# A change to a kernel

A Trainium2 kernel in Tile. Each change is traced through the code before it is run; then its result is given, and at the end why.

## The inputs

From the reference program:

~~~python
kernel_name = 'mk_flamingo_gated_d2_seqx_r8_d89b05'
~~~

The reference program's inputs, by name, type and shape:

~~~text
x: float32 [16, 64, 256]
ctx_2048: float32 [16, 64, 256]
mask_BxS2_ik0: int32 [16, 64]
g_xattn: float32 [2]
g_ffn: float32 [2]
L0_xattn_Wq: float32 [256, 256]
L0_xattn_bq: float32 [256]
L0_xattn_Wk: float32 [256, 256]
L0_xattn_bk: float32 [256]
L0_xattn_Wv: float32 [256, 256]
L0_xattn_bv: float32 [256]
L0_xattn_Wo: float32 [256, 256]
L0_xattn_bo: float32 [256]
L0_xattn_ln_gamma: float32 [256]
L0_xattn_ln_beta: float32 [256]
L0_xattn_residual_scale: float32 []
L0_ffn_rw1: float32 [256, 128]
L0_ffn_rw2: float32 [128, 8]
L0_ffn_w1: float32 [8, 256, 1024]
L0_ffn_b1: float32 [8, 1024]
L0_ffn_w2: float32 [8, 1024, 256]
L0_ffn_b2: float32 [8, 256]
L1_ffn_gate_weight: float32 [64, 256]
L1_ffn_inv_mapping: int32 [8, 8]
L1_ffn_mask_up_W: float32 [8, 256, 8]
L1_ffn_gate_W: float32 [8, 176, 256]
L1_ffn_gate_qa: float32 [8, 8, 8, 256]
L1_ffn_gate_qb: float32 [8, 8, 176, 8]
L1_ffn_gate_scale: float32 [8, 176]
L1_ffn_up_W: float32 [8, 176, 256]
L1_ffn_up_qa: float32 [8, 8, 8, 256]
L1_ffn_up_qb: float32 [8, 8, 176, 8]
L1_ffn_up_scale: float32 [8, 176]
L1_ffn_down_W: float32 [8, 256, 176]
L1_ffn_down_qa: float32 [8, 8, 8, 176]
L1_ffn_down_qb: float32 [8, 8, 256, 8]
L1_ffn_down_scale: float32 [8, 256]
L1_ffn_sh_gate_W: float32 [352, 256]
L1_ffn_sh_up_W: float32 [352, 256]
L1_ffn_sh_down_W: float32 [256, 352]
~~~

## The kernel

This version passes the check below. Parts that the changes do not touch are left out, as marked.

~~~python
from contextlib import ExitStack
import numpy as np
import concourse.bass as bass
import concourse.tile as tile
from concourse import mybir
from concourse.bass import ts
from concourse.masks import make_identity
from concourse._compat import with_exitstack
F32 = mybir.dt.float32
I32 = mybir.dt.int32
AF = mybir.ActivationFunctionType
ALU = mybir.AluOpType
AX = mybir.AxisListType
PSUM = bass.MemoryType.PSUM
DRAM = bass.MemoryType.DRAM
P = 128
B, S, H = 16, 64, 256
NT = B * S
NJ = NT // P
NB = NT // 512
NH, HD = 16, 16
HP = NH // 2
E0, I0 = 8, 1024
NM = I0 // P
# ... lines 25 to 32 left out
INORDER = {mybir.EngineType.PE, mybir.EngineType.DVE, mybir.EngineType.Activation}
WA_G, WA_U, WA_A, WA_QG, WA_QU, WA_N = 0, 352, 704, 960, 1136, 1312
WD_D, WD_A, WD_N = 0, 512, 640
WS_N = 2 * I1 + H
I2 = I1 - P
IB = 64 + I2
X_G, X_U, X_B, X_A, X_H = 0, 128, 256, 368, 496
X_Q, X_QB, X_N = 992, 1120, 1232
D_1, D_A1, D_2, D_A2, D_N = 0, 256, 320, 576, 640
# ... lines 42 to 47 stand in the diff
        self.short = short
        self.ntl = 20 if short else E0 + 2 * NT // P
        self.nfirst = 14 if short else E0 + NT // P
        self.more = self.ntl - E0
        self.groups = [(0, 2), (2, 4), (4, 6), (6, 8)] if short else [(0, 4), (4, 8)]
        self.tag = "s" if short else "g"
@with_exitstack
def flamingo(ctx: ExitStack, tc: tile.TileContext, a, out):
    nc = tc.nc
    flag = ctx.enter_context(tc.tile_pool(name="flag", bufs=1))
    wrong = flag.tile([P, 1], I32, tag="wrong", name="wrong")
    network(tc, a, out, Plan(True), wrong)
    again = nc.values_load(wrong[0:1, 0:1], min_val=0, max_val=1)
# ... lines 61 to 63 left out
def network(ctx: ExitStack, tc: tile.TileContext, a, out, plan, wrong):
    nc = tc.nc
    v, g, s, pe = nc.vector, nc.gpsimd, nc.scalar, nc.tensor
    const = ctx.enter_context(tc.tile_pool(name="const", bufs=1))
    per = ctx.enter_context(tc.tile_pool(name="per", bufs=1))
    sm = ctx.enter_context(tc.tile_pool(name="sm", bufs=3))
    ps_mm = ctx.enter_context(tc.tile_pool(name="ps_mm", bufs=4, space=PSUM))
    ps_o = ctx.enter_context(tc.tile_pool(name="ps_o", bufs=2, space=PSUM))
    ps_x = ctx.enter_context(tc.tile_pool(name="ps_x", bufs=1, space=PSUM))
    def mm():
        return ps_mm.tile([P, 512], F32, tag="mm", name="mm")
    def po():
        return ps_o.tile([P, 512], F32, tag="po", name="po")
    rt = ctx.enter_context(tc.tile_pool(name="rt", bufs=1))
    dram = ctx.enter_context(tc.tile_pool(name="dram", bufs=1, space=DRAM))
    front = ctx.enter_context(ExitStack())
    x = [per.tile([P, H], F32, tag=f"x{j}", name=f"x{j}") for j in range(NJ)]
    wa = front.enter_context(tc.tile_pool(name="wa", bufs=1))
# ... lines 82 to 105 left out
    ident = const.tile([P, P], F32, tag="ident", name="ident")
# ... lines 107 to 111 left out
    ones = const.tile([P, P], F32, tag="ones", name="ones")
# ... lines 113 to 115 left out
    m8, rev8, iota, umask = cst[:, 0:8], cst[:, 8:16], cst[:, 16:17], cst[:, 17:81]
# ... lines 117 to 122 left out
    tgx0, tgx1, tgf0, tgf1 = (tg[:, i : i + 1] for i in range(4))
    rs = const.tile([P, 1], F32, tag="rs", name="rs")
    v.tensor_scalar(rs, sc[:, 0:1], 0.0, 0.3, ALU.max, ALU.min)
    kept = tc.keep_in_program_order
# ... lines 127 to 142 left out
    def layernorm_parts(dsts, srcs, local=False):
# ... lines 144 to 146 left out
        for i, src in enumerate(srcs):
            st = sm.tile([P, 6], F32, tag="st", name="st")
# ... lines 149 to 158 left out
    def transposed(dst, tiles, keep=False):
        n = len(tiles)
        for c in range(2):
            p = mm()
            for i, t in enumerate(tiles):
                ins = pe.transpose(p[:, ts(i, P)], t[:, ts(c, P)], ident)
# ... lines 165 to 169 left out
    xs = dram.tile([E0 * CAP + P, HX], F32, tag="xs", name="xs")
    ys = dram.tile([2 * NT + plan.ntl * P, H], F32, tag="ys", name="ys")
# ... lines 172 to 176 left out
    low = rt.tile([P, 2 * E0, 2 * E0], F32, tag="low", name="low")
    thr = rt.tile([P, 8], F32, tag="thr", name="thr")
    eidx = rt.tile([P, 2 * E0], F32, tag="eidx", name="eidx")
    erow = rt.tile([P, E0], F32, tag="erow", name="erow")
    til = rt.tile([P, plan.more], F32, tag="til", name="til")
    spare = rt.tile([P, plan.ntl], F32, tag="spare", name="spare")
# ... lines 183 to 196 left out
    masks = rt.tile([P, NJ, 2, E0], F32, tag="masks", name="masks")
# ... lines 198 to 200 left out
    upto = rt.tile([P, len(plan.groups), E0], F32, tag="upto", name="upto")
    puts = []
    mk = rt.tile([P, NJ, 2], F32, tag="mk", name="mk")
    own = rt.tile([P, len(plan.groups), 2, E0], F32, tag="own", name="own")
    bad = rt.tile([P, 1], F32, tag="bad", name="bad")
    srow = rt.tile([P, NJ, 2], I32, tag="srow", name="srow")
    fr = front.enter_context(tc.tile_pool(name="fr", bufs=1))
    xna = fr.tile([P, 2, NJ, HX], F32, tag="xna", name="xna")
    xn0 = [[xna[:, k, j] for j in range(NJ)] for k in range(2)]
    def router(q):
        j0, j1 = plan.groups[q]
        js, nj = slice(j0, j1), j1 - j0
        def t4(n, *shape):
            return fr.tile([P, *(shape or (nj, E0))], F32, tag=f"{n}{nj}", name=n)
        def col(t):
            return t.unsqueeze(2).to_broadcast([P, nj, E0])
# ... lines 217 to 237 left out
        for k in range(2):
# ... lines 239 to 244 left out
            v.tensor_tensor(mask, eq, col(zz), ALU.is_equal)
            if k == 0:
                v.copy_predicated(left, mask.bitcast(I32), low1.unsqueeze(1).to_broadcast([P, nj, E0]))
        m2 = t4("m2")
        v.tensor_tensor(m2, masks[:, js, 0, :], masks[:, js, 1, :], ALU.add)
        v.tensor_reduce(own[:, q], masks[:, js].rearrange("p j k e -> p k e j"), AX.X, ALU.add)
        yield
        pe.matmul(pk, tri, m2, start=True, stop=False)
        if q:
            pe.matmul(pk, ones, upto[:, q - 1].unsqueeze(1).to_broadcast([P, nj, E0]), start=False, stop=False)
        for d in range(1, nj):
            pe.matmul(pk[:, d:nj, :], ones, m2[:, 0 : nj - d, :], start=False, stop=d == nj - 1)
        at = t4("at")
        v.scalar_tensor_tensor(at, pk, float(1 - P), erow.unsqueeze(1).to_broadcast([P, nj, E0]), ALU.add, ALU.add)
        ww = t4("ww", nj, 2, E0)
        v.tensor_tensor(ww, masks[:, js], at.unsqueeze(2).to_broadcast([P, nj, 2, E0]), ALU.mult)
        sf = t4("sf", nj, 2)
        v.tensor_reduce(sf, ww, AX.X, ALU.add)
        v.tensor_copy(srow[:, js], sf)
        v.tensor_tensor(upto[:, q], own[:, q, 0], own[:, q, 1], ALU.add)
        if q:
            v.tensor_tensor(upto[:, q], upto[:, q], upto[:, q - 1], ALU.add)
        def send(j, k):
            put = g.indirect_dma_start(
                out=xs,
                out_offset=bass.IndirectOffsetOnAxis(ap=srow[:, j, k : k + 1], axis=0),
                in_=xn0[k][j],
                in_offset=None,
            )
            if plan.short:
                kept(put)
            tc.declare_no_dep(put.ins, group="put" + plan.tag, reason="rows of their own")
            tc.add_to_no_dep_group("put" + plan.tag, put.ins)
        for j in range(j0, j1):
            for k in range(2):
                puts.append((send, j, k))
        yield
    def router_weights():
        d, z = fr.tile([P, NJ, E0], F32, tag="rd", name="rd"), fr.tile([P, NJ, 2], F32, tag="rz", name="rz")
        v.tensor_tensor(d, lg, top[:, :, 0].unsqueeze(2).to_broadcast([P, NJ, E0]), ALU.subtract)
        v.tensor_tensor(z, top, top[:, :, 0].unsqueeze(2).to_broadcast([P, NJ, 2]), ALU.subtract)
        s.activation(d, d, AF.Exp)
        s.activation(z, z, AF.Exp)
        zz = fr.tile([P, NJ], F32, tag="rzz", name="rzz")
# ... lines 289 to 294 stand in the diff
        rows = wa.tile([P, 3, H], F32, tag="rows", name="rows")
        for i in range(3):
            nc.sync.dma_start(rows[:, i, :], a["rows"][i : i + 1, :].to_broadcast([P, H]))
        mi = wa.tile([P, B], I32, tag="mi", name="mi")
        nc.sync.dma_start(mi, a["maskT"])
        mf = wa.tile([P, B], F32, tag="mf", name="mf")
        v.tensor_copy(mf, mi)
        att = wa.tile([P, B], F32, tag="att", name="att")
        v.tensor_scalar(att, mf, 0.5, None, ALU.is_gt)
        nb = wa.tile([P, B], F32, tag="nb", name="nb")
        v.tensor_scalar(nb, att, -1.0, 50.0, ALU.add, ALU.mult)
        zero = wa.tile([P, 4 * HX], F32, tag="zero", name="zero")
        g.memset(zero, 0.0)
        fills = [(xs[r : r + 4 * P], 4 * HX) for r in range(0, E0 * CAP, 4 * P)] + [(xs[E0 * CAP :], HX)]
        if plan.short:
            fills += [(ys[r : r + 4 * P], 4 * H) for r in range(0, 2 * NT, 4 * P)]
        def zeros(n=None):
            for d, w in fills[:n]:
                kept(nc.sync.dma_start(d.rearrange("(p i) d -> p (i d)", p=P), zero[:, :w]))
            del fills[:n]
        def general():
            def clean(dst, src, n):
                fin = tmp.tile([P, 512], F32, tag="fin", name="fin")[:, :n]
                lo = tmp.tile([P, 512], F32, tag="lo", name="lo")[:, :n]
                hi = tmp.tile([P, 512], F32, tag="hi", name="hi")[:, :n]
                v.tensor_scalar(fin, src, 0.0, 0.0, ALU.mult, ALU.is_equal)
                v.tensor_scalar(lo, src, 0.0, -LIM, ALU.min, ALU.max)
                v.tensor_scalar(hi, src, 0.0, LIM, ALU.max, ALU.min)
                v.tensor_tensor(dst, lo, hi, ALU.add)
                v.copy_predicated(dst, fin.bitcast(I32), src)
            zeros()
            router_constants()
            for q in range(NB):
                js = range(4 * q, 4 * q + 4)
                tok = ts(q, 512)
                atT = wk.tile([P, 2, 512], F32, tag="atT", name="atT")
                for c in range(2):
                    clean(atT[:, c, :], ctxT[:, c, tok], 512)
                kT = wk.tile([P, 2, 512], F32, tag="kT", name="kT")
                for i in range(2):
                    p = mm()
                    for k in range(2):
                        pe.matmul(p, wts["WkT"][:, k, ts(i, P)], atT[:, k, :], start=k == 0, stop=k == 1)
                    raw = tmp.tile([P, 512], F32, tag="raw", name="raw")
# ... lines 339 to 369 left out
                hts = []
                xns = [tmp.tile([P, H], F32, tag="xn", name="xn", bufs=4) for j in js]
                layernorm(xns, [x[j] for j in js])
                for xn in xns:
                    ht = wk.tile([P, H], F32, tag="ht", name="ht", bufs=4)
# ... lines 375 to 386 left out
                def scores(jj):
# ... lines 388 to 396 left out
                    for b2 in range(2):
# ... lines 398 to 409 left out
                        lo = tmp.tile([P, 512], F32, tag="slo", name="slo")
# ... lines 411 to 413 left out
                        ex = tmp.tile([P, HP, S], F32, tag="ex", name="ex", bufs=4)
# ... lines 415 to 473 left out
        def short():
# ... lines 475 to 548 left out
                exs[j] = ex = tmp.tile([P, 2, 512], F32, tag="ex", name="ex", bufs=3)
# ... lines 550 to 562 left out
            def attend(j):
                ex = exs.pop(j).rearrange("p b (h q) -> p b h q", q=S)
# ... lines 565 to 578 left out
                v.tensor_tensor(
                    cx.rearrange("p (h d) -> p h d", d=HD),
                    pav[:, :, 0:HD],
                    z.unsqueeze(2).to_broadcast([P, NH, HD]),
                    ALU.mult,
                )
            def turned(j):
                cts[j] = cxT = tmp.tile([P, 2, P], F32, tag="cxT", name="cxT")
                p = mm()
                cx = cxs.pop(j)
                for c in range(2):
                    pe.transpose(p[:, ts(c, P)], cx[:, ts(c, P)], ident)
                s.copy(cxT.rearrange("p c t -> p (c t)"), p[:, :H])
            def result(j):
                cxT = cts.pop(j)
                pd = po()[:, :H]
                pe.matmul(pd, ones[0:1, :], rows[0:1, 0, :], start=True, stop=False)
                for k in range(2):
                    pe.matmul(pd, cxT[:, k, :], wts["WoT"][:, k, :], start=False, stop=k == 1)
                st6 = sm.tile([P, 6], F32, tag="st", name="st")
# ... lines 599 to 603 left out
                d2 = tmp.tile([P, H], F32, tag="d2", name="d2")
                v.scalar_tensor_tensor(d2, pd, dmv[:, j, 0:1], tgg, ALU.subtract, ALU.mult)
                v.scalar_tensor_tensor(x[j], d2, r, x[j], ALU.mult, ALU.add)
            for q in range(NB):
                Vs[q] = V = wk.tile([P, 8, HP, 2, 17], F32, tag="V", name="V")
# ... lines 609 to 615 left out
            queries_of(0)
            cleared(0)
            spread(0)
            cleared(1)
            normed_of(1)
            keys_of(1)
            values_of(1)
            queries_of(1)
# ... lines 624 to 644 stand in the diff
                        scores(j)
                    if j == NJ:
                        spreads.close()
                    if j > 1:
                        turned(j - 2)
                    if 0 < j <= NJ:
                        attend(j - 1)
                    go(before.get(j, ()))
# ... lines 653 to 659 stand in the diff
            v.tensor_scalar(okd, dmv[:, :, 1], 1.0e30, None, ALU.is_lt)
            v.tensor_tensor(okk, okk, okd, ALU.add)
            v.tensor_reduce(bad, okk, AX.X, ALU.add)
            v.tensor_scalar(bad, bad, -1.0, 16.0, ALU.mult, ALU.add)
        if plan.short:
# ... lines 665 to 675 stand in the diff
        vs[q] = t = ck.tile([P, 8, HP, 34], F32, tag="V", name="V", bufs=1)
        nc.sync.dma_start(t, a["v1"][:, ts(q, 8)])
    kb = ck.tile([P, 2, 8, 2 * P], F32, tag="kb", name="kb", bufs=1)
    def cleared_keys(c):
        g.memset(kb[:, c], 0.0)
    def keys(j):
        for h in range(8):
            r = ts(h, HD)
            nc.sync.dma_start(
                kb[r, :, h, :],
                a["ctxT"].rearrange("(c p) t -> p c t", p=P)[r, :, j * P : (j + 2) * P],
            )
    yks = {}
    def outputs(q):
        for k in range(2):
            yks[q, k] = yk = ct.tile([P, 4, H], F32, tag=f"yk{k}", name=f"yk{k}", bufs=1)
            r = NT * k + 512 * q
            nc.sync.dma_start(yk, ys[r : r + 512, :].rearrange("(j p) d -> p j d", p=P))
    def normed(j, n=1):
        t = [ct.tile([P, H], F32, tag="xn", name="xn", bufs=5) for i in range(n)]
        xns.update(enumerate(t, j))
        return layernorm_parts(t, x[j : j + n])
    def attention_inputs(q):
        work = []
        for j in range(4 * q, 4 * q + 4):
            for k in range(2):
                ins = v.scalar_tensor_tensor(x[j], yks[q, k][:, j % 4, :], mg[:, j, k : k + 1], x[j], ALU.mult, ALU.add)
                if j > 3 and k == 0:
                    kept(ins)
            work.append(normed(j))
            next(work[-1])
            if len(work) > 1:
                next(work[-2], None)
        next(work[-1], None)
    def turned(j, dst):
        p = mm()
        xn = xns.pop(j)
        for c in range(2):
            pe.transpose(p[:, ts(c, P)], xn[:, ts(c, P)], ident)
        s.copy(dst, p[:, :H].rearrange("p (c t) -> p c t", c=2))
# ... lines 716 to 736 left out
        exs[j] = ex = ct.tile([P, NH, S], F32, tag="ex", name="ex", bufs=3)
# ... lines 738 to 809 left out
    def gate(q):
        def big(n, w=E1):
            return gr.tile([P, 4, w], F32, tag=n, name=n)
        def col(t, w, k):
            return t.unsqueeze(2).to_broadcast([P, w, k])
# ... lines 815 to 831 left out
        v.tensor_tensor(wdn, pe64, rest[:, :, 0:E1], ALU.subtract)
        yield
        p = mm()
        for i in range(4):
            pe.transpose(p[:E1, ts(i, P)], wdn[:, i, :], ident)
        wT = gr.tile([E1, 512], F32, tag="wT", name="wT", bufs=1)
        s.copy(wT, p[:E1, :])
        yield
        pf = po()
# ... lines 841 to 845 left out
        fk = fl.rearrange("p j (f k) -> p (j f) k", k=K1)
        sl = gr.tile([P, 4 * F1], F32, tag=f"scl{q}", name=f"scl{q}")
        v.tensor_reduce(sl, fk, AX.X, ALU.add)
# ... lines 849 to 851 left out
        v.tensor_scalar(so, fl, 0.0, -1.0e9, ALU.is_equal, ALU.mult)
        v.tensor_tensor(so, so, fl, ALU.add)
        z = sm.tile([P, 4 * F1], F32, tag="z32", name="z32")
        v.tensor_reduce(z, sk, AX.X, ALU.max)
        v.tensor_tensor(sk, sk, col(z, 4 * F1, K1), ALU.subtract)
        s.activation(so, so, AF.Exp)
        yield
        v.tensor_reduce(z, sk, AX.X, ALU.add)
        v.reciprocal(z, z)
        v.tensor_tensor(sk, sk, col(z, 4 * F1, K1), ALU.mult)
        yield
        p = mm()
        for i in range(4):
            pe.transpose(p[:E1, ts(i, P)], so[:, i, :], ident)
        t = gr.tile([P, 512], F32, tag=f"sT{q}", name=f"sT{q}")
        for i in range(2):
            s.copy(t[E1 * i : E1 * i + E1], p[:E1, :])
# ... lines 869 to 1070 stand in the diff
            attention_inputs(0)
            turn(t - 1)
            fetch(t + 2)
            queries(0)
            queries(1)
            u = up(t + 1)
            next(u)
            scores(0)
            next(u)
            d = down(t)
            next(d)
            weighted(0)
            scores(1)
            keys(2)
            both(d)
            fetch(t + 3)
            queries(2)
            folded(0, 0)
            u = up(t + 2)
            next(u)
# ... lines 1091 to 1094 left out
            next(u)
            attend(0, 1)
            queries(3)
            d = down(t + 1)
            next(d)
# ... lines 1100 to 1102 left out
            both(d)
            attend(1, 0)
            folded(1, 1)
            u = up(t + 3)
            next(u)
# ... lines 1108 to 1110 left out
            next(u)
            attend(2, 0)
            folded(2, 1)
            d = down(t + 2)
            next(d)
            attend(2, 1)
            folded(3, 0)
            both(d)
            attend(3, 0)
            folded(3, 1)
            for j in range(3):
                gate_inputs(j)
            attend(3, 1)
            d = down(t + 3)
            next(d)
            for j in range(3):
                logits(j)
# ... lines 1128 to 1133 stand in the diff
        hp = st.enter_context(tc.tile_pool(name="gh", bufs=5, side="right", reuse_waits="tile"))
        steps = [(q, f) for q in range(NB) for f in range(F1)]
        acc = [wk.tile([P, H], F32, tag=f"acc{j}", name=f"acc{j}") for j in range(NJ)]
        wxs = [wk.tile([P, X_N], F32, tag=f"wx{i}", name=f"wx{i}") for i in range(3)]
        for t in wxs:
            for o in (X_B, X_H + X_B, X_QB):
                g.memset(t[:, o + I2 : o + 64], 0.0)
        packs = {}
        def weights(n):
            q, f = steps[n]
            wx = wxs[n % 3]
            src = a["wx"][f]
            dst = wx[:, : 2 * X_H].rearrange("p (k c) -> p k c", k=2)
            for at, o, ob in ((WA_G, X_G, X_B), (WA_U, X_U, X_B + 64)):
                t = src[:, at : at + 2 * I1].rearrange("p (k i) -> p k i", k=2)
                nc.sync.dma_start(dst[:, :, o : o + P], t[:, :, :P])
                nc.sync.dma_start(dst[:, :, ob : ob + I2], t[:, :, P:])
            nc.sync.dma_start(dst[:, :, X_A:], src[:, WA_A:WA_QG].rearrange("p (k i) -> p k i", k=2))
            for h, at, ob in ((slice(0, KR), WA_QG, X_QB), (slice(KR, P), WA_QU, X_QB + 64)):
                nc.sync.dma_start(wx[h, X_Q:X_QB], src[h, at : at + P])
                nc.sync.dma_start(wx[:, ob : ob + I2], src[:, at + P : at + I1])
            wd = wp.tile([P, D_N], F32, tag="wd", name="wd", bufs=5)
            src = a["wd"][f]
            for o, at, w in ((0, WD_D, H), (D_A1, WD_A, KR)):
                nc.sync.dma_start(wd[:IC, o : o + w], src[:, at : at + w])
                nc.sync.dma_start(wd[IC:, o : o + w], src[: P - IC, at + w : at + 2 * w])
                nc.sync.dma_start(wd[64:IB, D_2 + o : D_2 + o + w], src[P - IC :, at + w : at + 2 * w])
            nc.sync.dma_start(wd[:KR, D_2:D_A2], a["wb"][f, :, :H])
            wm = wp.tile([P, P], F32, tag="wm", name="wm")
            for c in range(2):
                nc.sync.dma_start(wm[E1 * c : E1 * c + E1], a["wb"][f, :, H + c * P : H + c * P + P])
            ws = wp.tile([P, WS_N], F32, tag="ws", name="ws")
            nc.sync.dma_start(ws, a["ws"][f : f + 1, :].to_broadcast([P, WS_N]))
            for h, o in ((slice(0, KR), 0), (slice(KR, P), I1)):
                g.tensor_tensor(wx[h, X_Q:X_QB], wx[h, X_Q:X_QB], ws[h, o : o + P], ALU.mult)
                ob = X_QB + 64 * (o > 0)
                g.tensor_tensor(wx[:, ob : ob + I2], wx[:, ob : ob + I2], ws[:, o + P : o + I1], ALU.mult)
            g.tensor_tensor(wd[:KR, D_2:D_A2], wd[:KR, D_2:D_A2], ws[:KR, 2 * I1 :], ALU.mult)
            packs[n] = wx, wd, wm
        def shared(q):
            sh = wk.tile([P, 3, 512], F32, tag="sh", name="sh")
            for n, (i0, w) in enumerate(SH):
                pg, pu = mm(), mm()
# ... lines 1177 to 1201 left out
        def inputs(n):
# ... lines 1203 to 1206 left out
            for c in range(2):
                h = slice(E1 * c, E1 * c + E1)
                ins = pe.matmul(p[:, c, :], wm[h, :], sT[q][h, :], start=True, stop=True)
# ... lines 1210 to 1212 left out
        def up(n):
            wx, wd, wm = packs[n]
            wr, xe = wrs[n], xes.pop(n)
            def part(p, o, w):
                for k in range(2):
                    pe.matmul(p[:w], wx[:, k * X_H + o : k * X_H + o + w], xe[:, k, :], start=k == 0, stop=False)
            pa = mm()
            for k in range(2):
                o = k * X_H + X_A
                pe.matmul(pa, wx[:, o : o + P], xe[:, k, :], start=k == 0, stop=k == 1)
            aw = hp.tile([P, 512], F32, tag="aw", name="aw", bufs=2)
            v.tensor_tensor(aw, pa, wr, ALU.mult)
            pg, pu, pb = mm(), mm(), mm()
            part(pg, X_G, P)
            part(pu, X_U, P)
            part(pb, X_B, IB)
            for p, h in ((pg, slice(0, KR)), (pu, slice(KR, P))):
                kept(pe.matmul(p, wx[h, X_Q:X_QB], aw[h, :], start=False, stop=True))
            if n + 1 < len(steps) and steps[n + 1][0] == steps[n][0]:
                inputs(n + 1)
            kept(pe.matmul(pb[:IB], wx[:, X_QB:], aw, start=False, stop=True))
            h1s[n] = h1 = hp.tile([P, 512], F32, tag="h1", name="h1")
            d2s[n] = d2 = hp.tile([P, 512], F32, tag="d2", name="d2")
            s.activation(h1, pg, AF.Silu)
            v.tensor_tensor(h1, pu, h1, ALU.mult)
            s.activation(d2[64:IB], pb[:I2], AF.Silu)
            v.tensor_tensor(d2[64:IB], pb[64:IB], d2[64:IB], ALU.mult)
        def low(ns):
# ... lines 1241 to 1250 left out
        def down(n):
            q, f = steps[n]
            wd = packs.pop(n)[1]
            h1, d2 = h1s.pop(n), d2s.pop(n)
            for i in range(4):
                j = 4 * q + i
                p = po()
                pe.matmul(p[:, :H], h1[:, ts(i, P)], wd[:, D_1:D_A1], start=True, stop=False)
                pe.matmul(p[:, :H], d2[:IB, ts(i, P)], wd[:IB, D_2:D_A2], start=False, stop=True)
                o = i * F1 + f
                v.scalar_tensor_tensor(acc[j], p[:, :H], scl[q][:, o : o + 1], acc[j], ALU.mult, ALU.add)
                if f == F1 - 1:
                    v.scalar_tensor_tensor(x[j], acc[j], tgf1, x[j], ALU.mult, ALU.add)
                    store(j, x[j])
# ... lines 1265 to 1275 left out
        between = {
# ... lines 1277 to 1289 left out
        with tc.manual_schedule(engines=INORDER):
# ... lines 1291 to 1334 left out
def _arrays(i):
    perm = np.array([(2 * hp + q) * HD + d for q in range(2) for hp in range(HP) for d in range(HD)])
    tok = np.ascontiguousarray
    ctx = i["ctx_2048"]
# ... lines 1339 to 1414 left out
~~~

## The check

Each version is built for the chip and then run in the instruction-level simulator with its race detector on. The run must end, and the outputs must be finite and agree with the reference within bounds. A version can fail by a data race, a semaphore race, a deadlock, NaN or inf, wrong values, a read of memory that it has not written, or a refusal by the build. The simulator fills memory that was never written with NaN and refuses most reads of bytes that still belong to an earlier tile. Tile gives a tile its slot at its first write; tiles of one tag take their slots in the order in which the code first writes them, while other ready work may be reordered; a deadlock over slots is found when the kernel is built.

## Change 1, to the kernel above

~~~diff
--- before.py
+++ after.py
@@ -42,6 +42,7 @@
 CAP = NT + P
 FW = 4
 XG = 10
+EARLY = 3
 HX = H + 1
 class Plan:
     def __init__(self, short):
@@ -289,6 +290,35 @@
         v.tensor_reduce(zz, d, AX.X, ALU.add)
         v.reciprocal(zz, zz)
         v.tensor_tensor(mk, z, zz.unsqueeze(2).to_broadcast([P, NJ, 2]), ALU.mult)
+    tiles, later = {}, []
+    mg = rt.tile([P, NJ, 2], F32, tag="mg", name="mg")
+    if plan.short:
+        perm = rt.tile([P, E0], I32, tag="perm", name="perm")
+        prow = rt.tile([P, E0], I32, tag="prow", name="prow")
+        eix = rt.tile([P, EARLY], I32, tag="eix", name="eix")
+        turn8 = rt.tile([E0, E0], F32, tag="turn8", name="turn8")
+        full = rt.tile([P, 1], F32, tag="full", name="full")
+    def ranked():
+        def t8(n, *shape):
+            return fr.tile([P, *shape, E0], F32, tag=n, name=n)
+        p = po()[:, :E0]
+        pe.matmul(p, ones, upto[:, 1], start=True, stop=True)
+        key, enough, rank, which = t8("key"), t8("enough"), t8("rank"), t8("which")
+        over = t8("over", E0)
+        v.scalar_tensor_tensor(key, p, float(E0), rev8, ALU.mult, ALU.add)
+        e3 = [P, E0, E0]
+        v.tensor_tensor(over, key.unsqueeze(1).to_broadcast(e3), key.unsqueeze(2).to_broadcast(e3), ALU.is_gt)
+        v.tensor_reduce(rank, over, AX.X, ALU.add)
+        i8 = eidx[:, :E0]
+        v.tensor_tensor(over, rank.unsqueeze(1).to_broadcast(e3), i8.unsqueeze(2).to_broadcast(e3), ALU.is_equal)
+        v.tensor_tensor(over, over, i8.unsqueeze(1).to_broadcast(e3), ALU.mult)
+        v.tensor_reduce(which, over, AX.X, ALU.add)
+        v.tensor_scalar(eix, which[:, :EARLY], float(CAP), iota, ALU.mult, ALU.add)
+        v.tensor_copy(perm, which)
+        v.tensor_scalar(prow, which, float(CAP), None, ALU.mult)
+        v.tensor_scalar(turn8, rank[:E0, :], iota[:E0, :], None, ALU.is_equal)
+        v.tensor_scalar(enough, key, 8.0 * (P - 1), None, ALU.is_ge)
+        v.tensor_reduce(full, enough, AX.X, ALU.add)
     with ExitStack() as st:
         wk = st.enter_context(tc.tile_pool(name="wk", bufs=2))
         tmp = st.enter_context(tc.tile_pool(name="tmp", bufs=2))
@@ -624,21 +654,32 @@
             spread(1)
             zeros()
             r = [router(i) for i in range(len(plan.groups))]
+            def early():
+                for t in range(EARLY):
+                    tiles[t] = xg = rt.tile([P, HX], F32, tag=f"xg{t}", name=f"xg{t}")
+                    kept(
+                        g.indirect_dma_start(
+                            out=xg,
+                            out_offset=None,
+                            in_=xs,
+                            in_offset=bass.IndirectOffsetOnAxis(ap=eix[:, t : t + 1], axis=0),
+                        )
+                    )
             def send(n):
                 for put, *jk in puts[:n]:
                     put(*jk)
                 del puts[:n]
-            before = {5: [0], 6: [0], 7: [0, (2,), 1], 8: [1]}
-            behind = {
-                3: [0], 5: [0, 1], 7: [1, (1,), 2, (1,)],
-                9: [1, (2,), 2, 2, 3, (2,), 2, 2, (4,), 3, 3, 3, 3, (4,)],
-            }
+            before = {5: [0], 7: [1, (2,)], 8: [1, ranked, (2,)]}
+            behind = {3: [0], 4: [0], 5: [0, 1], 6: [0, 1], 7: [1, 2, (2,)], 8: [2, (2,)], 9: [2, 3, early]}
             def go(pieces):
                 for i in pieces:
                     if isinstance(i, tuple):
                         send(*i)
+                    elif callable(i):
+                        i()
                     else:
                         next(r[i])
+            later.append(go)
             with tc.manual_schedule(engines={mybir.EngineType.PE}):
                 for j in range(NJ + 2):
                     if j < NJ:
@@ -653,7 +694,6 @@
                     if j > 1:
                         result(j - 2)
                     go(behind.get(j, ()))
-            router_weights()
             okk = wa.tile([P, 8], F32, tag="okk", name="okk")
             v.tensor_scalar(okk, kq, 1.0e30, None, ALU.is_lt)
             okd = wa.tile([P, NJ], F32, tag="okd", name="okd")
@@ -665,11 +705,255 @@
             short()
         else:
             general()
+    moe = ctx.enter_context(ExitStack())
+    if moe:
+        st = moe
+        fw = st.enter_context(tc.tile_pool(name="fw", bufs=FW, side="right", reuse_waits="tile"))
+        wk = st.enter_context(tc.tile_pool(name="fk", bufs=1, side="right"))
+        hp = st.enter_context(tc.tile_pool(name="fh", bufs=2, side="right"))
+        tmp = st.enter_context(tc.tile_pool(name="ft", bufs=3, side="right"))
+        def fk(n, *shape, dt=F32):
+            return wk.tile([P, *shape], dt, tag=n, name=n)
+        cnt, act = fk("cnt", 2, 2, E0), fk("act", 2, E0)
+        eti, xrow = fk("eti", plan.more, dt=I32), fk("xrow", plan.more, dt=I32)
+        coef = fk("coef", NJ, 2, E0)
+        def tables():
+            pc = po()[:, : 4 * E0].rearrange("p (h k e) -> p h k e", h=2, e=E0)
+            n = len(plan.groups)
+            for q in range(n // 2):
+                pe.matmul(pc[:, 0], ones, own[:, q], start=q == 0, stop=q == n // 2 - 1)
+            for q in range(n):
+                pe.matmul(pc[:, 1], ones, own[:, q], start=q == 0, stop=q == n - 1)
+            v.tensor_copy(cnt, pc)
+            v.tensor_scalar(act, cnt[:, 1], 0.5, None, ALU.is_gt)
+            n = fk("n", 2, E0)
+            v.tensor_tensor(n, cnt[:, :, 0], cnt[:, :, 1], ALU.add)
+            ge = fk("ge", 2, E0, 8)
+            v.tensor_tensor(
+                ge,
+                n.unsqueeze(3).to_broadcast([P, 2, E0, 8]),
+                thr.unsqueeze(1).unsqueeze(1).to_broadcast([P, 2, E0, 8]),
+                ALU.is_ge,
+            )
+            nt = fk("nt", 2, E0)
+            v.tensor_reduce(nt, ge, AX.X, ALU.add)
+            v.tensor_tensor(nt[:, 1], nt[:, 1], nt[:, 0], ALU.subtract)
+            ntf = nt.rearrange("p h e -> p (h e)")
+            lo = fk("lo", 2 * E0, 2 * E0)
+            v.tensor_tensor(lo, ntf.unsqueeze(1).to_broadcast([P, 2 * E0, 2 * E0]), low, ALU.mult)
+            t0 = fk("t0", 2 * E0)
+            v.tensor_reduce(t0, lo, AX.X, ALU.add)
+            row0 = fk("row0", 2, E0)
+            v.tensor_copy(row0[:, 0], erow)
+            v.scalar_tensor_tensor(row0[:, 1], nt[:, 0], float(P), erow, ALU.mult, ALU.add)
+            row0f = row0.rearrange("p h e -> p (h e)")
+            v.scalar_tensor_tensor(row0f, t0, -float(P), row0f, ALU.mult, ALU.add)
+            te = fk("te", 2 * E0)
+            v.tensor_tensor(te, t0, ntf, ALU.add)
+            if plan.short:
+                ex = fk("ex", 4)
+                v.tensor_scalar(ex[:, 0:1], te[:, 2 * E0 - 1 :], plan.more + 0.5, None, ALU.is_gt)
+                v.tensor_scalar(ex[:, 1:2], te[:, E0 - 1 : E0], plan.nfirst - E0 + 0.5, None, ALU.is_gt)
+                pb = po()
+                pe.matmul(pb[:, 0:1], ones, bad, start=True, stop=True)
+                v.tensor_scalar(ex[:, 2:3], pb[:, 0:1], 0.5, None, ALU.is_gt)
+                v.tensor_scalar(ex[:, 3:4], full, EARLY - 0.5, None, ALU.is_lt)
+                anyof = fk("anyof", 1)
+                v.tensor_reduce(anyof, ex, AX.X, ALU.max)
+                v.tensor_copy(wrong, anyof)
+            all16 = [P, plan.more, 2 * E0]
+            tb = til.unsqueeze(2).to_broadcast(all16)
+            has, done = fk("has", plan.more, 2 * E0), fk("done", plan.more, 2 * E0)
+            v.tensor_tensor(has, tb, t0.unsqueeze(1).to_broadcast(all16), ALU.is_ge)
+            v.tensor_tensor(done, tb, te.unsqueeze(1).to_broadcast(all16), ALU.is_ge)
+            v.tensor_tensor(has, has, done, ALU.subtract)
+            et, rw, got = fk("et", plan.more), fk("rw", plan.more), fk("got", plan.more)
+            v.tensor_reduce(got, has, AX.X, ALU.add)
+            v.tensor_tensor(done, has, eidx.unsqueeze(1).to_broadcast(all16), ALU.mult)
+            v.tensor_reduce(et, done, AX.X, ALU.add)
+            v.tensor_copy(eti, et)
+            v.tensor_tensor(done, has, row0f.unsqueeze(1).to_broadcast(all16), ALU.mult)
+            v.tensor_reduce(rw, done, AX.X, ALU.add)
+            v.tensor_tensor(et, til, got, ALU.mult)
+            v.scalar_tensor_tensor(rw, et, float(P), rw, ALU.mult, ALU.add)
+            v.tensor_scalar(got, got, -float(E0 * CAP), float(E0 * CAP), ALU.mult, ALU.add)
+            v.tensor_tensor(xrow, rw, got, ALU.add)
+            v.tensor_scalar(mg, mk, tgf0, None, ALU.mult)
+            c0, c1 = fk("c0", NJ, E0), fk("c1", NJ, E0)
+            def col(k):
+                return mk[:, :, k].unsqueeze(2).to_broadcast([P, NJ, E0])
+            v.tensor_tensor(c0, masks[:, :, 0, :], col(0), ALU.mult)
+            v.tensor_tensor(c1, masks[:, :, 1, :], col(1), ALU.mult)
+            v.tensor_tensor(coef[:, :, 1, :], c0, c1, ALU.add)
+            for k, t in enumerate((c0, c1)):
+                v.tensor_tensor(
+                    t, act[:, k, :].unsqueeze(1).to_broadcast([P, NJ, E0]), masks[:, :, k, :], ALU.subtract
+                )
+                v.tensor_tensor(t, t, col(k), ALU.mult)
+            v.tensor_tensor(coef[:, :, 0, :], c0, c1, ALU.add)
+            v.tensor_tensor(coef[:, :, 1, :], coef[:, :, 1, :], coef[:, :, 0, :], ALU.add)
+        packs = {}
+        def weights(t):
+            if t < E0 and plan.short:
+                e = bass.ds(nc.sync.value_load(perm[0:1, t : t + 1], min_val=0, max_val=E0 - 1), 1)
+            elif t < E0:
+                e = slice(t, t + 1)
+            else:
+                e = bass.ds(nc.sync.value_load(eti[0:1, t - E0 : t - E0 + 1], min_val=0, max_val=E0 - 1), 1)
+            w1 = fw.tile([P, 2, I0], F32, tag="w1", name="w1")
+            nc.sync.dma_start(w1, a["w1"].rearrange("e (k p) i -> e p k i", p=P)[e])
+            b1 = fw.tile([P, NM], F32, tag="b1", name="b1")
+            nc.sync.dma_start(b1, a["b1T"][:, e, :])
+            w2 = fw.tile([P, NM, H], F32, tag="w2", name="w2")
+            nc.sync.dma_start(w2, a["w2"].rearrange("e (m p) d -> e p m d", p=P)[e])
+            packs[t] = w1, b1, w2
+        def rows(t):
+            xg = tmp.tile([P, HX], F32, tag="xg", name="xg", bufs=XG + 1)
+            if t < E0 and plan.short:
+                r = nc.sync.value_load(prow[0:1, t : t + 1], min_val=0, max_val=(E0 - 1) * CAP)
+                nc.sync.dma_start(xg, xs[bass.ds(r, P), :])
+            elif t < E0:
+                nc.sync.dma_start(xg, xs[CAP * t : CAP * t + P, :])
+            else:
+                r = nc.sync.value_load(xrow[0:1, t - E0 : t - E0 + 1], min_val=0, max_val=E0 * CAP)
+                nc.sync.dma_start(xg, xs[bass.ds(r, P), :])
+            tiles[t] = xg
+        def fetch(t):
+            xg = tiles[t]
+            to = tmp.tile([P, 1], F32, tag="to", name="to", bufs=8)
+            v.tensor_scalar(to, xg[:, H:], 0.0, spare[:, t : t + 1], ALU.is_equal, ALU.mult)
+            yrow = tmp.tile([P, 1], I32, tag="yrow", name="yrow", bufs=8)
+            v.scalar_tensor_tensor(yrow, xg[:, H:], -1.0, to, ALU.add, ALU.add)
+            p = mm()
+            for c in range(2):
+                pe.transpose(p[:, ts(c, P)], xg[:, ts(c, P)], ident)
+            xt = tmp.tile([P, 2, P], F32, tag="xt", name="xt")
+            v.tensor_copy(xt.rearrange("p c t -> p (c t)"), p[:, :H])
+            tiles[t] = xt, yrow
+        hts = {}
+        def up(t):
+            xt, (w1, b1, w2) = tiles[t][0], packs[t]
+            hts[t] = ht = hp.tile([P, NM, P], F32, tag="ht", name="ht")
+            for m4 in range(2):
+                p = mm()
+                for i in range(4):
+                    m = 4 * m4 + i
+                    for k in range(2):
+                        pe.matmul(p[:, ts(i, P)], w1[:, k, ts(m, P)], xt[:, k, :], start=k == 0, stop=k == 1)
+                for i in range(4):
+                    m = 4 * m4 + i
+                    s.activation(ht[:, m, :], p[:, ts(i, P)], AF.Gelu, bias=b1[:, m : m + 1])
+                yield
+        def down(t):
+            ht, w2, (xt, yrow) = hts.pop(t), packs.pop(t)[2], tiles.pop(t)
+            p = po()
+            for m in range(NM):
+                pe.matmul(p[:, :H], ht[:, m, :], w2[:, m, :], start=m == 0, stop=m == NM - 1)
+                if m == NM // 2 - 1:
+                    yield
+            y = tmp.tile([P, H], F32, tag="y", name="y", bufs=5)
+            v.tensor_copy(y, p[:, :H])
+            put = g.indirect_dma_start(
+                out=ys, out_offset=bass.IndirectOffsetOnAxis(ap=yrow, axis=0), in_=y, in_offset=None
+            )
+            tc.declare_no_dep(put.ins, group="ret" + plan.tag, reason="rows of their own")
+            tc.add_to_no_dep_group("ret" + plan.tag, put.ins)
+            if t < E0:
+                nc.sync.dma_start((cry if plan.short else cr)[t : t + 1, :], y[0:1, :])
+            yield
+        def constants(js):
+            for j in js:
+                p = mm()
+                pe.transpose(p[: 2 * E0, :P], coef[:, j].rearrange("p k e -> p (k e)"), ident)
+                cT = tmp.tile([2 * E0, P], F32, tag="cT", name="cT")
+                s.copy(cT, p[: 2 * E0, :P])
+                p = po()
+                pe.matmul(p[:, :H], cT, cr, start=True, stop=True)
+                v.scalar_tensor_tensor(x[j], p[:, :H], tgf0, x[j], ALU.mult, ALU.add)
+        def own_rows():
+            if plan.short:
+                constant_rows()
+                p = mm()
+                pe.matmul(p[:E0, :H], turn8, cry, start=True, stop=True)
+                s.copy(cr[:E0, :], p[:E0, :H])
+        between = {
+            7: [lambda: cleared_keys(0)],
+            8: [lambda: cleared_keys(1)],
+            9: [own_rows, lambda: constants(range(0, 4)), lambda: values(0)],
+            10: [lambda: constants(range(4, 8)), lambda: keys(0)],
+            plan.nfirst - 1: [lambda: outputs(0)],
+        }
+        cr = wk.tile([2 * E0, H], F32, tag="cr", name="cr")
+        b2c = wk.tile([P, 2, 2 * E0], F32, tag="b2c", name="b2c")
+        cry = wk.tile([E0, H], F32, tag="cry", name="cry")
+        def constant_rows():
+            g.memset(b2c, 0.0)
+            for k in range(2):
+                nc.sync.dma_start(b2c[:, k, E0:], a["b2T"][ts(k, P), :])
+            p = mm()
+            for k in range(2):
+                pe.transpose(p[: 2 * E0, ts(k, P)], b2c[:, k, :], ident)
+            s.copy(cr, p[: 2 * E0, :H])
+        def both(work):
+            for _ in work:
+                pass
+        def turn(t):
+            fetch(t + 2)
+            both(up(t + 1))
+            both(down(t))
+            if t + XG < plan.ntl:
+                rows(t + XG)
+            if t + FW < plan.ntl:
+                weights(t + FW)
+            for f in between.get(t, ()):
+                f()
+        if plan.short:
+            go = later[0]
+            for t in range(FW):
+                weights(t)
+            with tc.manual_schedule(engines={mybir.EngineType.PE}):
+                go([2, 2, 3, 3])
+                fetch(0)
+                go([(4,), 3])
+                both(up(0))
+                go([3, (4,)])
+                for t in range(EARLY, XG):
+                    rows(t)
+                fetch(1)
+                fetch(2)
+                both(up(1))
+                both(down(0))
+                weights(FW)
+                both(up(2))
+                router_weights()
+                tables()
+                both(down(1))
+                weights(FW + 1)
+                d = down(2)
+                next(d)
+                fetch(3)
+                both(d)
+                weights(FW + 2)
+                fetch(4)
+                both(up(3))
+            for t in range(XG, XG + 3):
+                rows(t)
+            t0 = EARLY
+        else:
+            for t in range(FW):
+                weights(t)
+            constant_rows()
+            tables()
+            for t in range(XG):
+                rows(t)
+            fetch(0)
+            fetch(1)
+            both(up(0))
+            t0 = 0
     front.close()
     ck = ctx.enter_context(tc.tile_pool(name="ck", bufs=2))
     ct = ctx.enter_context(tc.tile_pool(name="ct", bufs=2))
     gr = ctx.enter_context(tc.tile_pool(name="gr", bufs=1))
-    mg = rt.tile([P, NJ, 2], F32, tag="mg", name="mg", bufs=1)
     future = umask.bitcast(I32).unsqueeze(1).to_broadcast([P, NH, S])
     vs, xns, exs = {}, {}, {}
     def values(q):
@@ -869,202 +1153,9 @@
         sT[q] = t
         nc.sync.dma_start(sTd[q], t[:E1])
         yield
-    with ExitStack() as st:
-        fw = st.enter_context(tc.tile_pool(name="fw", bufs=FW, side="right", reuse_waits="tile"))
-        wk = st.enter_context(tc.tile_pool(name="fk", bufs=1, side="right"))
-        hp = st.enter_context(tc.tile_pool(name="fh", bufs=2, side="right"))
-        tmp = st.enter_context(tc.tile_pool(name="ft", bufs=3, side="right"))
-        def fk(n, *shape, dt=F32):
-            return wk.tile([P, *shape], dt, tag=n, name=n)
-        pc = po()[:, : 4 * E0].rearrange("p (h k e) -> p h k e", h=2, e=E0)
-        n = len(plan.groups)
-        for q in range(n // 2):
-            pe.matmul(pc[:, 0], ones, own[:, q], start=q == 0, stop=q == n // 2 - 1)
-        for q in range(n):
-            pe.matmul(pc[:, 1], ones, own[:, q], start=q == 0, stop=q == n - 1)
-        cnt = fk("cnt", 2, 2, E0)
-        v.tensor_copy(cnt, pc)
-        act = fk("act", 2, E0)
-        v.tensor_scalar(act, cnt[:, 1], 0.5, None, ALU.is_gt)
-        n = fk("n", 2, E0)
-        v.tensor_tensor(n, cnt[:, :, 0], cnt[:, :, 1], ALU.add)
-        ge = fk("ge", 2, E0, 8)
-        v.tensor_tensor(
-            ge,
-            n.unsqueeze(3).to_broadcast([P, 2, E0, 8]),
-            thr.unsqueeze(1).unsqueeze(1).to_broadcast([P, 2, E0, 8]),
-            ALU.is_ge,
-        )
-        nt = fk("nt", 2, E0)
-        v.tensor_reduce(nt, ge, AX.X, ALU.add)
-        v.tensor_tensor(nt[:, 1], nt[:, 1], nt[:, 0], ALU.subtract)
-        ntf = nt.rearrange("p h e -> p (h e)")
-        lo = fk("lo", 2 * E0, 2 * E0)
-        v.tensor_tensor(lo, ntf.unsqueeze(1).to_broadcast([P, 2 * E0, 2 * E0]), low, ALU.mult)
-        t0 = fk("t0", 2 * E0)
-        v.tensor_reduce(t0, lo, AX.X, ALU.add)
-        row0 = fk("row0", 2, E0)
-        v.tensor_copy(row0[:, 0], erow)
-        v.scalar_tensor_tensor(row0[:, 1], nt[:, 0], float(P), erow, ALU.mult, ALU.add)
-        row0f = row0.rearrange("p h e -> p (h e)")
-        v.scalar_tensor_tensor(row0f, t0, -float(P), row0f, ALU.mult, ALU.add)
-        te = fk("te", 2 * E0)
-        v.tensor_tensor(te, t0, ntf, ALU.add)
-        if plan.short:
-            ex = fk("ex", 3)
-            v.tensor_scalar(ex[:, 0:1], te[:, 2 * E0 - 1 :], plan.more + 0.5, None, ALU.is_gt)
-            v.tensor_scalar(ex[:, 1:2], te[:, E0 - 1 : E0], plan.nfirst - E0 + 0.5, None, ALU.is_gt)
-            pb = po()
-            pe.matmul(pb[:, 0:1], ones, bad, start=True, stop=True)
-            v.tensor_scalar(ex[:, 2:3], pb[:, 0:1], 0.5, None, ALU.is_gt)
-            anyof = fk("anyof", 1)
-            v.tensor_reduce(anyof, ex, AX.X, ALU.max)
-            v.tensor_copy(wrong, anyof)
-        all16 = [P, plan.more, 2 * E0]
-        tb = til.unsqueeze(2).to_broadcast(all16)
-        has, done = fk("has", plan.more, 2 * E0), fk("done", plan.more, 2 * E0)
-        v.tensor_tensor(has, tb, t0.unsqueeze(1).to_broadcast(all16), ALU.is_ge)
-        v.tensor_tensor(done, tb, te.unsqueeze(1).to_broadcast(all16), ALU.is_ge)
-        v.tensor_tensor(has, has, done, ALU.subtract)
-        et, rw, got = fk("et", plan.more), fk("rw", plan.more), fk("got", plan.more)
-        v.tensor_reduce(got, has, AX.X, ALU.add)
-        v.tensor_tensor(done, has, eidx.unsqueeze(1).to_broadcast(all16), ALU.mult)
-        v.tensor_reduce(et, done, AX.X, ALU.add)
-        eti = fk("eti", plan.more, dt=I32)
-        v.tensor_copy(eti, et)
-        v.tensor_tensor(done, has, row0f.unsqueeze(1).to_broadcast(all16), ALU.mult)
-        v.tensor_reduce(rw, done, AX.X, ALU.add)
-        v.tensor_tensor(et, til, got, ALU.mult)
-        v.scalar_tensor_tensor(rw, et, float(P), rw, ALU.mult, ALU.add)
-        v.tensor_scalar(got, got, -float(E0 * CAP), float(E0 * CAP), ALU.mult, ALU.add)
-        xrow = fk("xrow", plan.more, dt=I32)
-        v.tensor_tensor(xrow, rw, got, ALU.add)
-        v.tensor_scalar(mg, mk, tgf0, None, ALU.mult)
-        coef = fk("coef", NJ, 2, E0)
-        c0, c1 = fk("c0", NJ, E0), fk("c1", NJ, E0)
-        def col(k):
-            return mk[:, :, k].unsqueeze(2).to_broadcast([P, NJ, E0])
-        v.tensor_tensor(c0, masks[:, :, 0, :], col(0), ALU.mult)
-        v.tensor_tensor(c1, masks[:, :, 1, :], col(1), ALU.mult)
-        v.tensor_tensor(coef[:, :, 1, :], c0, c1, ALU.add)
-        for k, t in enumerate((c0, c1)):
-            v.tensor_tensor(
-                t, act[:, k, :].unsqueeze(1).to_broadcast([P, NJ, E0]), masks[:, :, k, :], ALU.subtract
-            )
-            v.tensor_tensor(t, t, col(k), ALU.mult)
-        v.tensor_tensor(coef[:, :, 0, :], c0, c1, ALU.add)
-        v.tensor_tensor(coef[:, :, 1, :], coef[:, :, 1, :], coef[:, :, 0, :], ALU.add)
-        packs, tiles = {}, {}
-        def weights(t):
-            if t < E0:
-                e = slice(t, t + 1)
-            else:
-                e = bass.ds(nc.sync.value_load(eti[0:1, t - E0 : t - E0 + 1], min_val=0, max_val=E0 - 1), 1)
-            w1 = fw.tile([P, 2, I0], F32, tag="w1", name="w1")
-            nc.sync.dma_start(w1, a["w1"].rearrange("e (k p) i -> e p k i", p=P)[e])
-            b1 = fw.tile([P, NM], F32, tag="b1", name="b1")
-            nc.sync.dma_start(b1, a["b1T"][:, e, :])
-            w2 = fw.tile([P, NM, H], F32, tag="w2", name="w2")
-            nc.sync.dma_start(w2, a["w2"].rearrange("e (m p) d -> e p m d", p=P)[e])
-            packs[t] = w1, b1, w2
-        def rows(t):
-            xg = tmp.tile([P, HX], F32, tag="xg", name="xg", bufs=XG + 2)
-            if t < E0:
-                nc.sync.dma_start(xg, xs[CAP * t : CAP * t + P, :])
-            else:
-                r = nc.sync.value_load(xrow[0:1, t - E0 : t - E0 + 1], min_val=0, max_val=E0 * CAP)
-                nc.sync.dma_start(xg, xs[bass.ds(r, P), :])
-            tiles[t] = xg
-        def fetch(t):
-            xg = tiles[t]
-            to = tmp.tile([P, 1], F32, tag="to", name="to", bufs=8)
-            v.tensor_scalar(to, xg[:, H:], 0.0, spare[:, t : t + 1], ALU.is_equal, ALU.mult)
-            yrow = tmp.tile([P, 1], I32, tag="yrow", name="yrow", bufs=8)
-            v.scalar_tensor_tensor(yrow, xg[:, H:], -1.0, to, ALU.add, ALU.add)
-            p = mm()
-            for c in range(2):
-                pe.transpose(p[:, ts(c, P)], xg[:, ts(c, P)], ident)
-            xt = tmp.tile([P, 2, P], F32, tag="xt", name="xt")
-            v.tensor_copy(xt.rearrange("p c t -> p (c t)"), p[:, :H])
-            tiles[t] = xt, yrow
-        hts = {}
-        def up(t):
-            xt, (w1, b1, w2) = tiles[t][0], packs[t]
-            hts[t] = ht = hp.tile([P, NM, P], F32, tag="ht", name="ht")
-            for m4 in range(2):
-                p = mm()
-                for i in range(4):
-                    m = 4 * m4 + i
-                    for k in range(2):
-                        pe.matmul(p[:, ts(i, P)], w1[:, k, ts(m, P)], xt[:, k, :], start=k == 0, stop=k == 1)
-                for i in range(4):
-                    m = 4 * m4 + i
-                    s.activation(ht[:, m, :], p[:, ts(i, P)], AF.Gelu, bias=b1[:, m : m + 1])
-                yield
-        def down(t):
-            ht, w2, (xt, yrow) = hts.pop(t), packs.pop(t)[2], tiles.pop(t)
-            p = po()
-            for m in range(NM):
-                pe.matmul(p[:, :H], ht[:, m, :], w2[:, m, :], start=m == 0, stop=m == NM - 1)
-                if m == NM // 2 - 1:
-                    yield
-            y = tmp.tile([P, H], F32, tag="y", name="y", bufs=5)
-            v.tensor_copy(y, p[:, :H])
-            put = g.indirect_dma_start(
-                out=ys, out_offset=bass.IndirectOffsetOnAxis(ap=yrow, axis=0), in_=y, in_offset=None
-            )
-            tc.declare_no_dep(put.ins, group="ret" + plan.tag, reason="rows of their own")
-            tc.add_to_no_dep_group("ret" + plan.tag, put.ins)
-            if t < E0:
-                nc.sync.dma_start(cr[t : t + 1, :], y[0:1, :])
-            yield
-        def constants(js):
-            for j in js:
-                p = mm()
-                pe.transpose(p[: 2 * E0, :P], coef[:, j].rearrange("p k e -> p (k e)"), ident)
-                cT = tmp.tile([2 * E0, P], F32, tag="cT", name="cT")
-                s.copy(cT, p[: 2 * E0, :P])
-                p = po()
-                pe.matmul(p[:, :H], cT, cr, start=True, stop=True)
-                v.scalar_tensor_tensor(x[j], p[:, :H], tgf0, x[j], ALU.mult, ALU.add)
-        between = {
-            7: [lambda: cleared_keys(0)],
-            8: [lambda: cleared_keys(1)],
-            9: [lambda: constants(range(0, 4)), lambda: values(0)],
-            10: [lambda: constants(range(4, 8)), lambda: keys(0)],
-            plan.nfirst - 1: [lambda: outputs(0)],
-        }
-        for t in range(FW):
-            weights(t)
-        b2c = wk.tile([P, 2, 2 * E0], F32, tag="b2c", name="b2c")
-        g.memset(b2c, 0.0)
-        for k in range(2):
-            nc.sync.dma_start(b2c[:, k, E0:], a["b2T"][ts(k, P), :])
-        cr = wk.tile([2 * E0, H], F32, tag="cr", name="cr")
-        p = mm()
-        for k in range(2):
-            pe.transpose(p[: 2 * E0, ts(k, P)], b2c[:, k, :], ident)
-        s.copy(cr, p[: 2 * E0, :H])
-        for t in range(XG):
-            rows(t)
-        fetch(0)
-        fetch(1)
-        def both(work):
-            for _ in work:
-                pass
-        both(up(0))
-        def turn(t):
-            fetch(t + 2)
-            both(up(t + 1))
-            both(down(t))
-            if t + XG < plan.ntl:
-                rows(t + XG)
-            if t + FW < plan.ntl:
-                weights(t + FW)
-            for f in between.get(t, ()):
-                f()
+    if moe:
         t = plan.ntl - 4
-        for i in range(t - 2):
+        for i in range(t0, t - 2):
             turn(i)
         with tc.manual_schedule(engines=INORDER):
             turn(t - 2)
@@ -1128,6 +1219,7 @@
             both(d)
             gate_inputs(3)
             logits(3)
+    moe.close()
     with ExitStack() as st:
         wk = st.enter_context(tc.tile_pool(name="gk", bufs=1, side="right", reuse_waits="tile"))
         wp = st.enter_context(tc.tile_pool(name="gw", bufs=3, side="right", reuse_waits="tile"))
~~~

### Trace

1. Hunks in order.
 - `EARLY = 3` is added.
 - `tiles`, `later`, `mg`, `perm`, `prow`, `eix`, `turn8`, `full` and `ranked()` are added. They use tag `po`, pool `rt`, and new `fr` tags.
 - In `short()`, `early()` gathers into `xg0..xg2` in `rt`. `before` and `behind` are rewritten, `go` accepts callables and is exported, and `router_weights()` is removed from its old place.
 - The expert block moves ahead of `front.close()`. It becomes `tables()`, with permuted `weights` and `rows`, `cry`, `own_rows`, `XG + 1` buffers and an unrolled short prologue.
 - The old block goes. The loop starts at `t0`, and `moe.close()` stands before the gate phase.

2. Do the router generators still advance the right number of times? The old schedule gives 5 `next` calls for each q. The new one gives:
 - q0: behind 3, behind 4, before 5, behind 5, behind 6 = 5.
 - q1: behind 5, behind 6, before 7, behind 7, before 8 = 5.
 - q2: behind 7, 8, 9 and two in `go([2, 2, 3, 3])` = 5.
 - q3: behind 9, two, one, one = 5.
 No StopIteration is added. Group q2 holds x[4], x[5]; `result(5)` runs at j=7 before `behind[7]`. Group q3 starts after `result(7)` at j=9. In both schedules, section 1 of q+1 precedes section 5 of q, and section 2 of q+1 follows it, so the single-buffer `fr` tags see no new crossing.

3. Are all puts sent, and none early? The fifth section appends 4.
 - q0's 4 appear in behind 6; two go in before 7, two in behind 7.
 - q1's 4 appear in before 8; two go there after `ranked`, two in behind 8.
 - At behind 9, `early` therefore follows exactly the 8 puts of tokens 0..511.
 - q2's 4 go in `(4,)`, q3's in the last `(4,)`. Total 16, complete before `rows(3)` is traced.

4. Can the early gather see rows not yet filled? `upto[:, 1]` is written in q1's fifth section, just before `ranked`. The ones matmul turns it into counts over the first 512 tokens. From `row0[:, 0] = erow`, an extra tile with `til == t0` starts at `erow`, so `erow` should be e*CAP + 128. Then `at = pk + 1 - 128 + erow` is e*CAP + 1 + pk. Row 0 stays zero and feeds the constant row, so a first tile holds 127 tokens, which matches `8.0 * (P - 1)`. If `rev8` lies in 0..7, count 126 gives at most 1015, below 1016; with a `rev8` of 8 it would reach 1016. The constant's definition is left out, so which of the two holds is not shown. If fewer than three experts reach the bound, `full < 2.5` sets `wrong`, and the general plan follows.

5. Ordering of that gather. It reads `xs` and is not in group "put". The first eight puts are RAW predecessors, and the last eight are WAR successors through Tile's tracking. The no-dependence declaration names only put members. Is completion across DMA needed? The Trainium skill's DMA page says that queue order does not order two DMAs and that a completion semaphore must be waited on. Tile generates those waits from the tracked `xs` accesses, which `in_=xs` and `out=xs` both name. That closes the gather's ordering.

6. Rank algebra. `over[a,b] = key[b] > key[a]`, reduced over b, gives rank[a]. Keys differ by `rev8`, so ranks are 0..7. Next, `over[r,e] = (rank[e] == r)` times e, reduced, gives which[r]. `eix = which*1152 + iota` has maximum 8064+127 = 8191, inside 8*1152+128 rows and exact in fp32. `perm` is 0..7, `prow` at most 7*CAP; both match the `value_load` bounds. `turn8[r,e] = (rank[e]==r)`. As lhsT with K=8 it gives out[e] = cry[rank[e]], which is what `cr[:E0]` needs. Legality: one PSUM input (`p`) in the `key` instruction; iota and rank start at partition 0.

7. Is `cr` whole before `constants`? `cry` rows 0..7 are written by down(0)..down(7). `own_rows` is first in `between[9]`, after down(9). `constant_rows` writes 16 rows of `cr`, then the copy replaces 0..7. The matmul reads all eight `cry` rows, each written. In the general plan `constant_rows` runs before any `cr[t]` DMA.

8. Prologue against turns 0, 1, 2. Fetch 0..4, up 0..3, down 0..2, weights 0..6 and rows up to 12 are done. `turn(3)` does fetch(5), up(4), down(3), rows(13), weights(7). Nothing is skipped, and `between` has no key below 7.

9. Slots.
 - `xg`: rows 3..9 make 7, rows 10..12 bring 10 tiles in total, of 11 slots; fetch(3) and fetch(4) release two.
 - `w1`: weights(4) follows up(0), and `w2` follows down(0). Weights 5 and 6 follow down(1) and down(2).
 - `ht`, two slots: up(2) comes after down(0), up(3) after down(1).
 - `xt`, three: fetch(3) after up(0), fetch(4) after up(1).
 - General: rows 0..9 use 10 of 11, and turn(0) releases before rows(10).
 - `po`, two slots: `down(2)` holds one across fetch(3), which uses `mm`. `ranked`, `pc` and `pb` are consumed by DVE with no later PE work needed. No cycle appears.

10. Data read by moved code. `router_weights` now runs after all q3 sections and before `tables`, so `mk` is written before `mg` and `coef`. `lg` and `top` still live, since `rt` stays open. `bad` is computed at the end of `short()`. `xrow` and `eti` are first loaded by rows(10) and weights(8), after `tables`. In general, the `mk` writer is in left-out lines, and the diff does not alter it.

11. Name binding. `def rows(t)` rebinds the tile `rows`, but every `result(j)` ran inside `short()`. `tables` reads `low` before `def low(ns)` rebinds it. Inside `tables`, `t0` and `n` are local. `wk` and `tmp` are rebound while q2 and q3 routers are unfinished, and the attention pools are closed. The printed router sections allocate only from `fr`; lines 217 to 237 are left out, so this is not fully provable. `ExitStack()` is truthy, so `if moe:` runs.

12. Space and pool nesting. The expert pools are `side="right"`, while `front` is on the other side, so closing `front` first keeps each side stack-like. They now coexist with `wa` and `fr`: `fw` is about 64 KiB, `fh` 8, `ft` about 22, against a `wa` whose contents are partly unseen. The total cannot be formed; `rt` grows by about 3 KiB. `moe.close()` frees everything before the gate pools, as the old `with` did.

13. Weighing. No printed line yields a fault. Remaining risks are a tile in the unseen router lines from a closed pool, and the unseen space sum. The riskiest new access is the early gather from `xs`; `behind[8]`'s `(2,)` followed by `early` in `behind[9]`, together with the `full` test, likely closes it. The forecast is a pass.

Verdict before the run: it passes the check (chance of passing: 76 in 100).

### Result

The version read memory that it had not written, or went out of bounds.

~~~text
RuntimeError: Attempt to read data for sbuf tensor xrow_1284 (id: 271) accessed memory that's potentially conflicting with
  - qb_203 (line 517, id: 67)
~~~

## Trying a fix

The message says that a read of `xrow` met bytes still held by `qb`, an earlier tile: `xrow` had not been written over them. Line 517 and id 67 belong to `qb_203`, id 271 to `xrow_1284`. With `E0 = 8` and `XG = 10`, the short prologue's `for t in range(EARLY, XG)` calls `rows(3)` to `rows(9)`. For `t` of 8 and 9, `rows` takes the branch that loads `xrow[0:1, t - E0 : t - E0 + 1]`, but `tables()`, which writes `xrow`, is called only later in that prologue. Step 10 wrongly makes `rows(10)` the first load. The added loop set the fault off. Rows 8 and 9 have to be issued after `tables()`. The loop behind the prologue already loads computed rows there, so it can start at `E0`. Moving `tables()` forward would instead defeat the early expert work. The reads of `eti` begin with `weights(8)` in `turn(4)`, and the general plan calls `tables()` before `rows`, so neither repeats the slip.

~~~diff
--- before.py
+++ after.py
@@ -918,5 +918,5 @@
                 both(up(0))
                 go([3, (4,)])
-                for t in range(EARLY, XG):
+                for t in range(EARLY, E0):
                     rows(t)
                 fetch(1)
@@ -937,5 +937,5 @@
                 fetch(4)
                 both(up(3))
-            for t in range(XG, XG + 3):
+            for t in range(E0, XG + 3):
                 rows(t)
             t0 = EARLY
~~~

Before `tables()` only rows 3 to 7 are loaded, through `prow`, which `ranked` has written. Rows 8 to 12 follow `tables()`, so every `xrow` load has its writer ahead. The total stays at ten tiles of tag `xg` in eleven slots, and `turn(3)` still continues with row 13. No space is added. The remaining risk is a fault that this read hid, in the early gather, the manual schedule or the unseen lines. Chance of passing: 77 in 100.

The patched version passed the check.

The pass confirms that loading rows 8 and 9 after `tables()` removes the refused read; the patched version was not run on a chip. The patch cures the fault. It gives up only the early issue of those two loads, which now stand behind `both(up(3))`. They could also stand directly after `tables()`. Both hunks ran together, so neither was tested alone.

## Why change 1 failed

The deciding rule is the check's stated refusal to read bytes that still belong to an earlier tile; the printed code supplies the order. Before the change, the single `for t in range(XG)` loop stood behind `v.tensor_tensor(xrow, rw, got, ALU.add)`, so every load from `xrow` had its writer ahead of it.

A chip would be harmed too (not run): the loaded word becomes the DMA's row in `xs[bass.ds(r, P), :]`, so tiles 8 and 9 would take their rows from a stale number, and the later `xrow` write cannot correct that.

The trace in hindsight. Step 10 went wrong in the `xrow` half of its sentence on first loads; the `eti` half holds. Step 9 had already counted "rows 3..9 make 7" but used the numbers only for slots. Putting 8 and 9 through the branch in `rows` would have shown the two early loads.

Step 8 listed "rows up to 12" as done without asking which index table each row needs. Step 13 then named the early gather as the riskiest access, although its index `eix` is written in `ranked` beforehand; the unguarded one was `xrow`. Its "No printed line yields a fault" was false. The patched version left the gather as it was and passed.

To carry over. When a prologue is moved ahead of the code that computes its index tables, run each prefetch loop over its full range and, at every branch threshold such as `E0`, check that the table which that branch loads is already written.
